# A change to a kernel

A Trainium2 kernel in Tile for eight cores. Each change is traced through the code before it is run; then its result is given, and at the end why.

## The inputs

From the reference program:

~~~python
kernel_name = 'mk_adj_preln_d2_adj_512_12f1bc'
~~~

The reference program's inputs, by name, type and shape, before any split over the cores:

~~~text
x: bfloat16 [64, 256, 512]
adj: bfloat16 [256, 256]
L0_gnn_Wq: bfloat16 [512, 512]
L0_gnn_bq: bfloat16 [512]
L0_gnn_Wk: bfloat16 [512, 512]
L0_gnn_bk: bfloat16 [512]
L0_gnn_Wv: bfloat16 [512, 512]
L0_gnn_bv: bfloat16 [512]
L1_gnn_Wq: bfloat16 [512, 512]
L1_gnn_Wk: bfloat16 [512, 512]
L1_gnn_Wv: bfloat16 [512, 512]
~~~

## The kernel

This version passes the check below.

~~~python
from concourse import mybir
from concourse.libnrt import PhysicalAddress, logical_to_physical_core_id
from concourse.kernels.custom_comms.operand import get_peer_info
from concourse.masks import make_identity
BF = mybir.dt.bfloat16
F32 = mybir.dt.float32
I32 = mybir.dt.int32
ALU = mybir.AluOpType
ACTF = mybir.ActivationFunctionType
ET = mybir.EngineType
NB = 8
EPS = 1e-5
L_MIN, L_MAX = 1e-15, 1e15
def input_shard_spec():
    return {"x": (("core_a", "core_b", "hbm"), None, None)}
def kernel(tc, ins, outs):
    nc = tc.nc
    x, adj, out = ins["x"], ins["adj"], outs[0]
    pieces = [(b, 0, 2, 0, 512) for b in range(NB - 3)]
    pieces += [
        (b, t, t + 1, c, c + 256) for b in (NB - 3, NB - 2) for t in (0, 1) for c in (0, 256)
    ]
    pieces += [(NB - 1, t, t + 1, c, c + 256) for c in (0, 256) for t in (0, 1)]
    with (
        tc.sbuf_pool(name="const", bufs=1) as cp,
        tc.sbuf_pool(name="work", bufs=3) as wp,
        tc.sbuf_pool(name="xin", bufs=8) as xin,
        tc.sbuf_pool(name="xs", bufs=3) as xp,
        tc.sbuf_pool(name="pt", bufs=8) as ptp,
        tc.sbuf_pool(name="exact", bufs=2) as exp,
        tc.sbuf_pool(name="small", bufs=8) as sp,
        tc.psum_pool(name="pp", bufs=3) as pp,
        tc.psum_pool(name="pscore", bufs=4) as psp,
        tc.psum_pool(name="pav", bufs=1) as pav,
        tc.sbuf_pool(name="gather", bufs=1) as gp,
    ):
      recv = []
      for i, (b, lo, hi, c0, c1) in enumerate(pieces):
        size = (hi - lo) * (c1 - c0)
        if b < NB - 3:
            recv.append(nc.dram_tensor(f"recv{i}", [128, 7, size], BF))
        else:
            recv.append(gp.tile([128, 7, size], BF, name=f"recv{i}"))
      srecv = nc.dram_tensor("srecv", [NB, 128, 7, 1024], BF)
      flags = gp.tile([1, 8, 128], BF, name="flags")
      with tc.collective(
            replica_groups=[list(range(8))], shared_outs=[r[:] for r in recv] + [srecv[:], flags[:]],
            sems=len(pieces) + 2
      ) as cc:
        xt = {}
        def load_x(b):
            t = xin.tile([128, 2, 512], BF, name="xt")
            nc.sync.dma_start(out=t[:], in_=x[b].rearrange("(p t) d -> p t d", t=2))
            xt[b] = t
        def load_w(name, eng):
            t = cp.tile([128, 4, 512], BF, name="w_" + name)
            eng.dma_start(out=t[:], in_=ins[name].rearrange("(k p) e -> p k e", p=128))
            return t
        w1q = cp.tile([128, 4, 512], BF, name="w1q")
        w1k = cp.tile([128, 4, 512], BF, name="w1k")
        def load_w1(t, name, e, eng):
            eng.dma_start(out=t[:, e, :], in_=ins[name][e * 128 : e * 128 + 128, :])
        load_w1(w1k, "L1_gnn_Wk", 0, nc.sync)
        load_w1(w1q, "L1_gnn_Wq", 0, nc.scalar)
        xt[0] = xin.tile([128, 2, 512], BF, name="xt")
        for t in range(2):
            nc.sync.dma_start(
                out=xt[0][:, t, :], in_=x[0].rearrange("(p t) d -> p t d", t=2)[:, t, :]
            )
        load_w1(w1q, "L1_gnn_Wq", 1, nc.scalar)
        nc.scalar.dma_start(
            out=w1q[:, 2:4, :], in_=ins["L1_gnn_Wq"][256:512, :].rearrange("(k p) e -> p k e", p=128)
        )
        for e in range(1, 4):
            load_w1(w1k, "L1_gnn_Wk", e, nc.sync)
        ident = cp.tile([128, 128], BF, name="ident")
        make_identity(nc, ident[:])
        mhalf = cp.tile([128, 2], F32, name="mhalf")
        nc.vector.memset(mhalf[:], -0.5)
        ones = cp.tile([128, 1], BF, name="ones")
        nc.vector.memset(ones[:], 1.0)
        wq = load_w("L0_gnn_Wq", nc.sync)
        wk = load_w("L0_gnn_Wk", nc.sync)
        bqT = cp.tile([128, 4], BF, name="bqT")
        bkT = cp.tile([128, 4], BF, name="bkT")
        nc.scalar.dma_start(out=bqT[:], in_=ins["L0_gnn_bq"].rearrange("(k p) -> p k", p=128), allow_slow_non_contiguous=True)
        nc.scalar.dma_start(out=bkT[:], in_=ins["L0_gnn_bk"].rearrange("(k p) -> p k", p=128), allow_slow_non_contiguous=True)
        wv = load_w("L0_gnn_Wv", nc.sync)
        adjraw = cp.tile([128, 2, 256], BF, name="adjraw")
        nc.sync.dma_start(out=adjraw[:], in_=adj.rearrange("(p t) n -> p t n", t=2))
        load_x(1)
        w1v = load_w("L1_gnn_Wv", nc.sync)
        bvb = cp.tile([128, 512], BF, name="bvb")
        nc.sync.dma_start(out=bvb[:], in_=ins["L0_gnn_bv"][None, :].broadcast_to([128, 512]))
        for b in range(2, NB):
            load_x(b)
        sums = cp.tile([128, NB, 4, 2, 2], F32, name="sums")
        adjN = cp.tile([128, 2, 256], BF, name="adjN")
        maskT = cp.tile([128, 2, 256], BF, name="maskT")
        NV = 3
        vaug = [cp.tile([128, 2, 8, 65], BF, name=f"vaug{i}") for i in range(NV)]
        amat = cp.tile([128, 4, 512], BF, name="amat")
        wvT = cp.tile([128, 4, 512], BF, name="wvT")
        for v in vaug:
            nc.gpsimd.memset(v[:, :, :, 64:65], 1.0)
        def prep_adj():
            for t in range(2):
                nc.gpsimd.tensor_copy(
                    adjN[:, t, :].rearrange("p (s q) -> p s q", s=2),
                    adjraw[:, t, :].rearrange("p (q s) -> p s q", s=2),
                )
        def prep_mask():
            ps = pp.tile([128, 1024], BF, name="pb")
            for tj in range(2):
                for ti in range(2):
                    nc.tensor.transpose(
                        ps[:, tj * 256 + ti * 128 : tj * 256 + ti * 128 + 128],
                        adjN[:, ti, tj * 128 : tj * 128 + 128],
                        ident[:],
                    )
            nc.vector.tensor_scalar(
                maskT[:].rearrange("p a b -> p (a b)"), ps[:, 0:512], 0.0, None, ALU.not_equal
            )
        pa = []
        def prep_A(es):
            if not pa:
                pa.extend(psp.tile([128, 512], F32, name="sc") for _ in range(4))
            for e in es:
                for k in range(4):
                    nc.tensor.matmul(
                        pa[k][:], lhsT=w1q[:, e, k * 128 : k * 128 + 128], rhs=w1k[:, e, :],
                        start=e == 0, stop=e == 3,
                    )
        def ev_A():
            for k in range(4):
                nc.scalar.copy(amat[:, k, :], pa[k][:])
        def prep_wv(half):
            ps = pp.tile([128, 1024], BF, name="pb")
            for kk in range(2):
                for e in range(4):
                    k = half * 2 + kk
                    nc.tensor.transpose(
                        ps[:, kk * 512 + e * 128 : kk * 512 + e * 128 + 128],
                        w1v[:, e, k * 128 : k * 128 + 128],
                        ident[:],
                    )
            nc.scalar.copy(
                wvT[:, half * 2 : half * 2 + 2, :].rearrange("p a b -> p (a b)"), ps[:]
            )
        hT = {}
        lns = {}
        def ln_stat(src, key, b, t):
            if t == 0:
                lns[key, b] = (
                    sp.tile([128, 2, 6], F32, name="st"),
                    sp.tile([128, 2, 2], F32, name="mv"),
                    sp.tile([128, 2], F32, name="rs"),
                    wp.tile([128, 2, 512], BF, name="xn"),
                )
            nc.vector.bn_stats(out=lns[key, b][0][:, t, :], in_=src[:, t, :])
        def ln_rstd(key, b):
            st, mv, rs, _ = lns[key, b]
            for t in range(2):
                nc.vector.bn_aggr(out=mv[:, t, :], in_=st[:, t, :])
            nc.vector.tensor_scalar(rs[:], mv[:, :, 1], EPS, None, ALU.add)
            nc.gpsimd.tensor_tensor(rs[:], rs[:], mhalf[:], ALU.pow)
        def ln_norm(src, key, b):
            _, mv, rs, xn = lns[key, b]
            for t in range(2):
                nc.vector.tensor_scalar(
                    xn[:, t, :], src[:, t, :], mv[:, t, 0:1], rs[:, t : t + 1], ALU.subtract, ALU.mult
                )
        def tr(key, b):
            xn = lns[key, b][3]
            h = wp.tile([128, 4, 256], BF, name="hT" + key)
            hT[key, b] = h
            if (key, b) == ("b", NB - 1):
                for kk in range(2):
                    ps = psp.tile([128, 2, 256], BF, name="sc")
                    for k in range(2):
                        for t in range(2):
                            nc.tensor.transpose(
                                ps[:, k, t * 128 : t * 128 + 128],
                                xn[:, t, kk * 256 + k * 128 : kk * 256 + k * 128 + 128],
                                ident[:],
                            )
                    if kk == 0:
                        nc.vector.tensor_scalar(h[:, 0:2, :], ps[:], 0.0, None, ALU.max)
                    else:
                        nc.scalar.activation(h[:, 2:4, :], ps[:], ACTF.Relu)
                return
            ps = pp.tile([128, 1024], BF, name="pb")
            for k in range(4):
                for t in range(2):
                    nc.tensor.transpose(
                        ps[:, k * 256 + t * 128 : k * 256 + t * 128 + 128],
                        xn[:, t, k * 128 : k * 128 + 128],
                        ident[:],
                    )
            nc.vector.tensor_scalar(
                h[:].rearrange("p k c -> p (k c)"), ps[:], 0.0, None, ALU.max
            )
        qT, kT, xb, x1, uT, v1 = {}, {}, {}, {}, {}, {}
        def xbias(b):
            xb[b] = xp.tile([128, 2, 512], BF, name="xb")
            for t in range(2):
                nc.gpsimd.tensor_tensor(xb[b][:, t, :], xt[b][:, t, :], bvb[:], ALU.add)
        def Q(b):
            def qk(w, store, name, bias, ep):
                def f():
                    if ep == 0:
                        store[b] = wp.tile([128, 4, 256], BF, name=name)
                    h = hT["a", b]
                    ps = pp.tile([128, 2, 256], F32, name="pb")
                    for ee in range(2):
                        e = ep * 2 + ee
                        for k in range(4):
                            nc.tensor.matmul(
                                ps[:, ee, :], lhsT=w[:, k, e * 128 : e * 128 + 128], rhs=h[:, k, :],
                                start=k == 0, stop=k == 3,
                            )
                    if w is wq and b < 2:
                        nc.vector.tensor_tensor(
                            store[b][:, ep * 2 : ep * 2 + 2, :], ps[:],
                            bias[:, ep * 2 : ep * 2 + 2, None].broadcast_to([128, 2, 256]), ALU.add,
                        )
                        return
                    for ee in range(2):
                        e = ep * 2 + ee
                        nc.scalar.activation(
                            store[b][:, e, :], ps[:, ee, :], ACTF.Identity, bias=bias[:, e : e + 1]
                        )
                return f
            def vv(t):
                def f():
                    h = hT["a", b]
                    ps = pp.tile([128, 512], F32, name="pb")
                    for k in range(4):
                        nc.tensor.matmul(
                            ps[:], lhsT=h[:, k, t * 128 : t * 128 + 128], rhs=wv[:, k, :],
                            start=k == 0, stop=k == 3,
                        )
                    nc.scalar.copy(
                        vaug[b % NV][:, t, :, 0:64], ps[:].rearrange("p (h d) -> p h d", h=8)
                    )
                return f
            return [
                qk(wq, qT, "qT", bqT, 0), qk(wk, kT, "kT", bkT, 0), vv(0), vv(1),
                qk(wq, qT, "qT", bqT, 1), qk(wk, kT, "kT", bkT, 1),
            ]
        ptile, ys = {}, {}
        def S(b, hp):
            ps = [psp.tile([128, 2, 256], F32, name="sc") for _ in range(2)]
            pt = [ptp.tile([128, 512], BF, name="pt") for _ in range(2)]
            ptile[b, hp] = pt
            for jt in range(2):
                for hf in range(2):
                    r = slice(hf * 64, hf * 64 + 64)
                    nc.tensor.matmul(
                        ps[hf][:, jt, :],
                        lhsT=kT[b][r, hp, jt * 128 : jt * 128 + 128],
                        rhs=qT[b][r, hp, :],
                        start=True, stop=True,
                    )
            for hf in range(2):
                nc.scalar.activation(
                    pt[hf][:], ps[hf][:].rearrange("p a b -> p (a b)"), ACTF.Exp, scale=0.125
                )
        def M(b, hp, halves=(0, 1), eng=nc.vector):
            pt = ptile[b, hp]
            for hf in halves:
                eng.tensor_tensor(
                    pt[hf][:], pt[hf][:], maskT[:].rearrange("p a b -> p (a b)"), ALU.mult
                )
        def V(b, hp, alt=False):
            if hp == 0:
                ys[b] = wp.tile([128, 2, 512], BF, name="y")
            y, pt = ys[b], ptile[b, hp]
            pool, name = (psp, "sc") if alt else (pav, "po")
            po = pool.tile([128, 2, 2, 65], F32, name=name)
            for hf in range(2):
                for it in range(2):
                    for jt in range(2):
                        nc.tensor.matmul(
                            po[:, it, hf, :],
                            lhsT=pt[hf][:, jt * 256 + it * 128 : jt * 256 + it * 128 + 128],
                            rhs=vaug[b % NV][:, jt, hp * 2 + hf, :],
                            start=jt == 0, stop=jt == 1,
                        )
            rl = sums[:, b, hp, :, :]
            nc.vector.reciprocal(rl, po[:, :, :, 64])
            nc.vector.tensor_tensor(
                y[:, :, hp * 128 : hp * 128 + 128].rearrange("p t (h d) -> p t h d", h=2),
                po[:, :, :, 0:64],
                rl[:, :, :, None].broadcast_to([128, 2, 2, 64]),
                ALU.mult,
            )
            if hp == 3:
                x1[b] = xp.tile([128, 2, 512], BF, name="x1")
                eng = nc.vector if b >= NB - 2 else nc.gpsimd
                for t in range(2):
                    eng.tensor_tensor(x1[b][:, t, :], y[:, t, :], xb[b][:, t, :], ALU.add)
                    if b == NB - 1:
                        ln_stat(x1[b], "b", b, t)
        def U(b):
            def uu(ep):
                def f():
                    if ep == 0:
                        uT[b] = wp.tile([128, 4, 256], BF, name="uT")
                    h = hT["b", b]
                    if b == NB - 1 and ep == 1:
                        for e in (2, 3):
                            ps = pp.tile([128, 256], F32, name="pb")
                            for k in range(4):
                                nc.tensor.matmul(
                                    ps[:], lhsT=amat[:, k, e * 128 : e * 128 + 128], rhs=h[:, k, :],
                                    start=k == 0, stop=k == 3,
                                )
                            nc.scalar.copy(uT[b][:, e, :], ps[:])
                        return
                    ps = pp.tile([128, 2, 256], F32, name="pb")
                    for ee in range(2):
                        e = ep * 2 + ee
                        for k in range(4):
                            nc.tensor.matmul(
                                ps[:, ee, :], lhsT=amat[:, k, e * 128 : e * 128 + 128], rhs=h[:, k, :],
                                start=k == 0, stop=k == 3,
                            )
                    nc.scalar.copy(uT[b][:, ep * 2 : ep * 2 + 2, :], ps[:])
                return f
            def vv(t):
                def f():
                    if t == 0:
                        v1[b] = wp.tile([128, 2, 512], BF, name="v1")
                    h = hT["b", b]
                    ps = pp.tile([128, 512], F32, name="pb")
                    for k in range(4):
                        nc.tensor.matmul(
                            ps[:], lhsT=h[:, k, t * 128 : t * 128 + 128], rhs=wvT[:, k, :],
                            start=k == 0, stop=k == 3,
                        )
                    nc.scalar.copy(v1[b][:, t, :], ps[:])
                return f
            return [uu(0), uu(1), vv(0), vv(1)]
        def R(b):
            s = {}
            def rel():
                h = hT["b", b]
                s["rel"] = wp.tile([128, 2, 256], BF, name="rel")
                ps = pp.tile([128, 2, 256], F32, name="pb")
                for mt in range(2):
                    for k in range(4):
                        nc.tensor.matmul(
                            ps[:, mt, :], lhsT=h[:, k, mt * 128 : mt * 128 + 128], rhs=uT[b][:, k, :],
                            start=k == 0, stop=k == 3,
                        )
                nc.vector.tensor_tensor(s["rel"][:], ps[:], adjN[:], ALU.mult)
            def sq():
                s["sq"] = wp.tile([128, 2, 256], BF, name="sq")
                if b >= NB - 2:
                    nc.vector.tensor_tensor(s["sq"][:], s["rel"][:], s["rel"][:], ALU.mult)
                    return
                nc.scalar.square(s["sq"][:], s["rel"][:])
            def nr():
                sq = s["sq"]
                nr = pav.tile([128, 2], F32, name="po")
                for nt in range(2):
                    for mt in range(2):
                        nc.tensor.matmul(
                            nr[:, nt : nt + 1], lhsT=sq[:, mt, nt * 128 : nt * 128 + 128], rhs=ones[:],
                            start=mt == 0, stop=mt == 1,
                        )
                rn = sp.tile([128, 2], F32, name="rn")
                nc.vector.tensor_copy(rn[:], nr[:])
                nc.gpsimd.tensor_tensor(rn[:], rn[:], mhalf[:], ALU.pow)
                s["rn"] = rn
                s["x2"] = xp.tile([128, 2, 512], BF, name="x2")
            def out(nt, alt=False):
                s.setdefault("po", [])
                pool, name = (psp, "sc") if alt else (pp, "pb")
                po = pool.tile([128, 512], F32, name=name)
                for mt in range(2):
                    nc.tensor.matmul(
                        po[:], lhsT=s["rel"][:, mt, nt * 128 : nt * 128 + 128], rhs=v1[b][:, mt, :],
                        start=mt == 0, stop=mt == 1,
                    )
                s["po"].append(po)
            vps = {}
            def v_part(c, mt):
                if not v1.get(b):
                    v1[b] = wp.tile([128, 2, 512], BF, name="v1")
                if mt == 0:
                    vps[c] = pp.tile([128, 2, 256], F32, name="pb")
                h = hT["b", b]
                for k in range(4):
                    nc.tensor.matmul(
                        vps[c][:, mt, :], lhsT=h[:, k, mt * 128 : mt * 128 + 128],
                        rhs=wvT[:, k, c : c + 256], start=k == 0, stop=k == 3,
                    )
                nc.scalar.copy(v1[b][:, mt, c : c + 256], vps[c][:, mt, :])
            def out_cols(c, nt):
                po = psp.tile([128, 256], F32, name="sc")
                for mt in range(2):
                    nc.tensor.matmul(
                        po[:], lhsT=s["rel"][:, mt, nt * 128 : nt * 128 + 128],
                        rhs=v1[b][:, mt, c : c + 256], start=mt == 0, stop=mt == 1,
                    )
                nc.vector.scalar_tensor_tensor(
                    s["x2"][:, nt, c : c + 256], po[:], s["rn"][:, nt : nt + 1],
                    x1[b][:, nt, c : c + 256], ALU.mult, ALU.add,
                )
            def rel_cols(n):
                if n == 0:
                    s["rel"] = wp.tile([128, 2, 256], BF, name="rel")
                    s["sq"] = wp.tile([128, 2, 256], BF, name="sq")
                    s["rn"] = sp.tile([128, 2], F32, name="rn")
                    s["x2"] = xp.tile([128, 2, 512], BF, name="x2")
                h, c = hT["b", b], slice(n * 128, n * 128 + 128)
                ps = psp.tile([128, 2, 128], F32, name="sc")
                for mt in range(2):
                    for k in range(4):
                        nc.tensor.matmul(
                            ps[:, mt, :], lhsT=h[:, k, mt * 128 : mt * 128 + 128],
                            rhs=uT[b][:, k, c], start=k == 0, stop=k == 3,
                        )
                nc.vector.tensor_tensor(s["rel"][:, :, c], ps[:], adjN[:, :, c], ALU.mult)
            def nr_cols(n):
                pool, name = (pav, "po") if n == 0 else (psp, "sc")
                nr, rn = pool.tile([128, 1], F32, name=name), s["rn"][:, n : n + 1]
                for mt in range(2):
                    nc.tensor.matmul(
                        nr[:], lhsT=s["sq"][:, mt, n * 128 : n * 128 + 128], rhs=ones[:],
                        start=mt == 0, stop=mt == 1,
                    )
                nc.vector.tensor_copy(rn, nr[:])
                nc.gpsimd.tensor_tensor(rn, rn, mhalf[:, 0:1], ALU.pow)
            def sq_cols(n):
                rel, sq = (s[x][:, :, n * 128 : n * 128 + 128] for x in ("rel", "sq"))
                nc.vector.tensor_tensor(sq, rel, rel, ALU.mult)
            def res(nt, c0=0, c1=512):
                nc.vector.scalar_tensor_tensor(
                    s["x2"][:, nt, c0:c1], s["po"][nt][:, c0:c1], s["rn"][:, nt : nt + 1],
                    x1[b][:, nt, c0:c1], ALU.mult, ALU.add,
                )
            def res_pool(nt):
                tmp = cp.tile([128, 512], F32, name=f"tmp{nt}")
                nc.scalar.activation(
                    tmp[:], s["po"][nt][:], ACTF.Copy, scale=s["rn"][:, nt : nt + 1]
                )
                nc.gpsimd.tensor_tensor(s["x2"][:, nt, :], tmp[:], x1[b][:, nt, :], ALU.add)
            def send_x2(ts=(0, 1)):
                ship([i for i, p in enumerate(pieces) if p[0] == b and p[1] in ts], s["x2"])
            return {
                "rel": rel, "sq": sq, "nr": nr, "out": out, "res": res, "res_pool": res_pool,
                "v_part": v_part, "out_cols": out_cols, "rel_cols": rel_cols, "nr_cols": nr_cols, "sq_cols": sq_cols, "ship": send_x2, "x2": lambda: s["x2"],
            }
        def arriving(arm):
            total = 0
            for s in range(1, 8):
                sa = PhysicalAddress.from_phys(logical_to_physical_core_id(arm.logical + s))
                total += bin(get_peer_info(sa, arm.pa).peer_dma_mask).count("1")
            return total
        def send(arm, dst, src, sem):
            ta = PhysicalAddress.from_phys(logical_to_physical_core_id(arm.logical - arm.logical % 8))
            cc.remote_dma(
                dst, src, remote_sem=cc.sems[sem], pid=ta.pnc, routing_id=ta.rid,
                dma_engine_mask=get_peer_info(arm.pa, ta).peer_dma_mask,
            )
        def ship(ids, x2):
            eng = [ET.Pool, ET.SP]
            last = pieces[ids[0]][0] == NB - 1
            for arm in tc.SwitchCoreId(eng + [ET.Activation] * last, n=128):
                r = arm.logical % 8
                if r == 0:
                    outv = out[pieces[ids[0]][0]].rearrange("(p t) d -> p t d", t=2)
                    if last:
                        nc.scalar.dma_start(out=outv[:, :, 0:256], in_=x2[:, :, 0:256])
                    else:
                        nc.sync.dma_start(out=outv, in_=x2[:])
                for i in ids:
                    b, lo, hi, c0, c1 = pieces[i]
                    src = x2[:, lo:hi, c0:c1]
                    outv = out.rearrange("(r b) (p t) d -> b p r t d", b=NB, t=2)[b]
                    if r == 0:
                        if i == 0:
                            cc.wait_entry_barrier(synchronizes=[recv[i][:]])
                        cc.wait_inc(cc.sems[i], arriving(arm), acquire=[recv[i][:]])
                        nc.sync.dma_start(
                            out=outv[:, 1:8, lo:hi, c0:c1],
                            in_=recv[i][:].rearrange("p r (t f) -> p r t f", t=hi - lo),
                        )
                        if last and i == ids[0]:
                            nc.sync.dma_start(
                                out=outv[:, 0, :, 256:512], in_=x2[:, :, 256:512]
                            )
                    else:
                        send(
                            arm, recv[i][:, r - 1, :].rearrange("p (t d) -> p t d", t=hi - lo), src, i
                        )
        bad = cp.tile([1, 1], I32, name="bad")
        def check_sums():
            flat = sums[:].rearrange("p b h t f -> p (b h t f)")
            off = cp.tile([128, 128], F32, name="off")
            offb = cp.tile([128, 128], BF, name="offb")
            nc.gpsimd.tensor_scalar(
                off[:], flat, 1.0 / L_MAX, 1.0 / L_MIN, ALU.max, ALU.min
            )
            nc.gpsimd.tensor_tensor(off[:], flat, off[:], ALU.subtract)
            nc.gpsimd.tensor_tensor(offb[:], off[:], off[:], ALU.mult)
            return offb
        def count_sums(offb):
            tot = psp.tile([1, 128], F32, name="sc")
            nc.tensor.matmul(tot[:], lhsT=ones[:], rhs=offb[:], start=True, stop=True)
            mine = cp.tile([1, 128], BF, name="mine")
            nc.vector.tensor_scalar(mine[:], tot[:], 0.0, None, ALU.is_equal)
            return mine
        def share_flag(mine):
            inc = cc.remote_dma_broadcast_einops(
                flags[:], mine[:], remote_sem=cc.sems[len(pieces)], repeat="R p f -> S p R f"
            )
            cc.wait_inc(cc.sems[len(pieces)], inc, acquire=[flags[:]])
        def read_flag():
            fs = sp.tile([1, 1], F32, name="fs")
            nc.vector.reduce_sum(fs[:], flags[:].rearrange("p r f -> p (r f)"), axis=mybir.AxisListType.X)
            nc.vector.tensor_copy(bad[:], fs[:])
        def exact_attention(b):
            y = ys[b] = wp.tile([128, 2, 512], BF, name="y")
            for h in range(8):
                r = slice(h % 2 * 64, h % 2 * 64 + 64)
                for it in range(2):
                    ps = psp.tile([128, 256], F32, name="sc")
                    nc.tensor.matmul(
                        ps[:], lhsT=qT[b][r, h // 2, it * 128 : it * 128 + 128],
                        rhs=kT[b][r, h // 2, :], start=True, stop=True,
                    )
                    sc = exp.tile([128, 256], F32, name="sf")
                    nc.vector.scalar_tensor_tensor(
                        sc[:], ps[:], 0.125, negm[:, it, :], ALU.mult, ALU.add
                    )
                    m = sp.tile([128, 1], F32, name="mx")
                    nc.vector.reduce_max(m[:], sc[:], axis=mybir.AxisListType.X)
                    nc.vector.tensor_scalar(m[:], m[:], -1.0, None, ALU.mult)
                    pe = exp.tile([128, 256], BF, name="pe")
                    nc.scalar.activation(pe[:], sc[:], ACTF.Exp, bias=m[:])
                    tp = psp.tile([128, 2, 128], BF, name="sc")
                    for jt in range(2):
                        nc.tensor.transpose(tp[:, jt, :], pe[:, jt * 128 : jt * 128 + 128], ident[:])
                    pT = exp.tile([128, 2, 128], BF, name="pT")
                    nc.vector.tensor_copy(pT[:], tp[:])
                    po = pav.tile([128, 65], F32, name="po")
                    for jt in range(2):
                        nc.tensor.matmul(
                            po[:], lhsT=pT[:, jt, :], rhs=vaug[b % NV][:, jt, h, :],
                            start=jt == 0, stop=jt == 1,
                        )
                    rl = sp.tile([128, 1], F32, name="rl")
                    nc.vector.reciprocal(rl[:], po[:, 64:65])
                    nc.vector.tensor_scalar(
                        y[:, it, h * 64 : h * 64 + 64], po[:, 0:64], rl[:], None, ALU.mult
                    )
            x1[b] = xp.tile([128, 2, 512], BF, name="x1")
            nc.vector.tensor_tensor(x1[b][:], y[:], xb[b][:], ALU.add)
        negm = cp.tile([128, 2, 256], F32, name="negm")
        def exact():
            nc.vector.tensor_scalar(negm[:], adjN[:], 0.0, -1e9, ALU.is_equal, ALU.mult)
            for b in range(NB):
                ln_stat(xt[b], "a", b, 0)
                ln_stat(xt[b], "a", b, 1)
                ln_rstd("a", b)
                ln_norm(xt[b], "a", b)
                tr("a", b)
                run(Q(b))
                xbias(b)
                exact_attention(b)
                ln_stat(x1[b], "b", b, 0)
                ln_stat(x1[b], "b", b, 1)
                ln_rstd("b", b)
                ln_norm(x1[b], "b", b)
                tr("b", b)
                run(U(b))
                r = R(b)
                r["rel"]()
                r["sq"]()
                r["nr"]()
                for nt in range(2):
                    r["out"](nt)
                    r["res"](nt)
                ship_exact(b, r["x2"]())
            collect_exact()
        def ship_exact(b, x2):
            for arm in tc.SwitchCoreId([ET.Pool, ET.SP], n=128):
                r = arm.logical % 8
                if r == 0:
                    nc.sync.dma_start(
                        out=out[b].rearrange("(p t) d -> p t d", t=2), in_=x2[:]
                    )
                else:
                    send(arm, srecv[b][:, r - 1, :], x2[:].rearrange("p t d -> p (t d)"), len(pieces) + 1)
        def collect_exact():
            outv = out.rearrange("(r b) (p t) d -> b p r (t d)", b=NB, t=2)
            for arm in tc.SwitchCoreId([ET.Pool, ET.SP], n=128):
                if arm.logical % 8 == 0:
                    cc.wait_inc(cc.sems[len(pieces) + 1], NB * arriving(arm), acquire=[srecv[:]])
                    for b in range(NB):
                        nc.sync.dma_start(out=outv[b][:, 1:8, :], in_=srecv[b])
        def run(us):
            for u in us:
                u()
        L = NB - 1
        with tc.manual_schedule(engines={ET.PE, ET.DVE, ET.Activation, ET.Pool}):
            junk = cp.tile([128, 512], BF, name="junk")
            nc.vector.memset(junk[:], 0.5)
            warm = pp.tile([128, 512], F32, name="pb")
            for _ in range(6):
                nc.tensor.matmul(warm[:], lhsT=junk[:, 0:128], rhs=junk[:], start=True, stop=True)
            ln_stat(xt[0], "a", 0, 0)
            ln_stat(xt[0], "a", 0, 1)
            ln_rstd("a", 0)
            ln_norm(xt[0], "a", 0)
            prep_adj()
            prep_A(range(3))
            tr("a", 0)
            prep_A([3])
            ev_A()
            q = Q(0)
            run(q[:2])
            ln_stat(xt[1], "a", 1, 0)
            q[2]()
            ln_stat(xt[1], "a", 1, 1)
            ln_rstd("a", 1)
            q[3]()
            prep_mask()
            S(0, 0)
            S(0, 1)
            ln_norm(xt[1], "a", 1)
            q[4]()
            tr("a", 1)
            M(0, 0)
            q[5]()
            M(0, 1)
            xbias(0)
            R_ = {b: R(b) for b in range(NB)}
            q = Q(1)
            V(0, 0)
            q[0]()
            ln_stat(xt[2], "a", 2, 0)
            q[1]()
            V(0, 1)
            S(0, 2)
            S(0, 3)
            ln_stat(xt[2], "a", 2, 1)
            ln_rstd("a", 2)
            q[2]()
            M(0, 2)
            prep_wv(0)
            M(0, 3)
            V(0, 2)
            ln_norm(xt[2], "a", 2)
            q[3]()
            xbias(1)
            V(0, 3)
            S(1, 0)
            S(1, 1)
            prep_wv(1)
            q[4]()
            tr("a", 2)
            M(1, 0)
            q[5]()
            M(1, 1)
            for i in range(1, NB - 2):
                q, u = Q(i + 1), U(i - 1) if i else None
                a, b, r = i + 2, i - 1, R_.get(i - 2)
                fa, fb = a < NB, b >= 0
                if r:
                    V(i, 0)
                    r["rel"]()
                    q[0]()
                    V(i, 1)
                    r["sq"]()
                    q[1]()
                else:
                    q[0]()
                    ln_stat(x1[0], "b", 0, 0)
                    V(i, 0)
                    q[1]()
                    ln_stat(x1[0], "b", 0, 1)
                    ln_rstd("b", 0)
                    V(i, 1)
                if fb:
                    ln_norm(x1[b], "b", b)
                S(i, 2)
                S(i, 3)
                if r:
                    r["nr"]()
                    r["out"](0)
                    r["out"](1)
                q[2]()
                if r:
                    r["res"](0)
                    r["res"](1)
                M(i, 2)
                if fb:
                    tr("b", b)
                else:
                    prep_wv(0)
                q[3]()
                M(i, 3)
                if r:
                    r["ship"]()
                V(i, 2)
                if fb:
                    u[0]()
                else:
                    prep_wv(1)
                if fa:
                    ln_stat(xt[a], "a", a, 0)
                V(i, 3)
                q[4]()
                if fa:
                    ln_stat(xt[a], "a", a, 1)
                    ln_rstd("a", a)
                q[5]()
                if fb:
                    u[1]()
                if fa:
                    ln_norm(xt[a], "a", a)
                xbias(i + 1)
                S(i + 1, 0)
                S(i + 1, 1)
                ln_stat(x1[i], "b", i, 0)
                if fb:
                    u[2]()
                M(i + 1, 0)
                if fa:
                    tr("a", a)
                ln_stat(x1[i], "b", i, 1)
                ln_rstd("b", i)
                if fb:
                    u[3]()
                M(i + 1, 1)
            q, u, r, r1, r2 = Q(L), U(L - 2), R_[L - 3], R_[L - 2], R_[L - 1]
            i = L - 1
            V(i, 0)
            r["rel"]()
            ln_norm(x1[i - 1], "b", i - 1)
            q[0]()
            V(i, 1)
            r["sq"]()
            q[1]()
            tr("b", i - 1)
            S(i, 2)
            S(i, 3)
            r["nr"]()
            r["out"](0)
            r["out"](1)
            u[0]()
            r["res"](0)
            r["res"](1)
            M(i, 2)
            q[4]()
            M(i, 3)
            r["ship"]()
            xbias(L)
            V(i, 2)
            q[5]()
            V(i, 3)
            u[1]()
            S(L, 0)
            S(L, 1)
            ln_stat(x1[i], "b", i, 0)
            ln_stat(x1[i], "b", i, 1)
            ln_rstd("b", i)
            u[2]()
            u[3]()
            M(L, 0)
            M(L, 1)
            r1["rel"]()
            r1["sq"]()
            S(L, 2)
            S(L, 3)
            ln_norm(x1[i], "b", i)
            q[2]()
            r1["nr"]()
            q[3]()
            tr("b", i)
            M(L, 3, eng=nc.gpsimd)
            M(L, 2)
            r1["out"](0, True)
            r1["out"](1, True)
            r1["res_pool"](0)
            r1["res_pool"](1)
            V(L, 0, True)
            V(L, 1, True)
            r1["ship"]()
            u = U(i)
            V(L, 2)
            u[0]()
            V(L, 3, True)
            ok = check_sums()
            u[1]()
            ln_rstd("b", L)
            u[2]()
            r2["rel"]()
            r2["sq"]()
            ln_norm(x1[L], "b", L)
            u[3]()
            r2["nr"]()
            mine = count_sums(ok)
            r2["out"](0, True)
            tr("b", L)
            r2["out"](1, True)
            for nt in range(2):
                for c in (0, 256):
                    r2["res"](nt, c, c + 256)
            share_flag(mine)
            r2["ship"]()
            u, r = U(L), R_[L]
            u[0]()
            u[1]()
            r["v_part"](0, 0)
            r["rel_cols"](0)
            r["sq_cols"](0)
            r["rel_cols"](1)
            r["v_part"](0, 1)
            r["nr_cols"](0)
            r["sq_cols"](1)
            r["v_part"](256, 0)
            r["out_cols"](0, 0)
            r["nr_cols"](1)
            r["out_cols"](0, 1)
            r["v_part"](256, 1)
            r["out_cols"](256, 0)
            r["out_cols"](256, 1)
            r["ship"]()
            read_flag()
        flag = nc.values_load(bad[:])
        with tc.If(flag < 8 * 128):
            exact()
~~~

## The check

Each version is built for the chip and then run in the instruction-level simulator with its race detector on. The run must end, and the outputs must be finite and agree with the reference within bounds. A version can fail by a data race, a semaphore race, a deadlock, NaN or inf, wrong values, a read of memory that it has not written, or a refusal by the build. The simulator fills memory that was never written with NaN and refuses most reads of bytes that still belong to an earlier tile. Tile gives a tile its slot at its first write; tiles of one tag take their slots in the order in which the code first writes them, while other ready work may be reordered; a deadlock over slots is found when the kernel is built.

## Change 1, to the kernel above

~~~diff
--- before.py
+++ after.py
@@ -89,7 +89,6 @@
         adjraw = cp.tile([128, 2, 256], BF, name="adjraw")
         nc.sync.dma_start(out=adjraw[:], in_=adj.rearrange("(p t) n -> p t n", t=2))
         load_x(1)
-        w1v = load_w("L1_gnn_Wv", nc.sync)
         bvb = cp.tile([128, 512], BF, name="bvb")
         nc.sync.dma_start(out=bvb[:], in_=ins["L0_gnn_bv"][None, :].broadcast_to([128, 512]))
         for b in range(2, NB):
@@ -101,6 +100,7 @@
         vaug = [cp.tile([128, 2, 8, 65], BF, name=f"vaug{i}") for i in range(NV)]
         amat = cp.tile([128, 4, 512], BF, name="amat")
         wvT = cp.tile([128, 4, 512], BF, name="wvT")
+        nc.sync.dma_start_transpose(out=wvT[:], in_=ins["L1_gnn_Wv"][:, :])
         for v in vaug:
             nc.gpsimd.memset(v[:, :, :, 64:65], 1.0)
         def prep_adj():
@@ -134,19 +134,6 @@
         def ev_A():
             for k in range(4):
                 nc.scalar.copy(amat[:, k, :], pa[k][:])
-        def prep_wv(half):
-            ps = pp.tile([128, 1024], BF, name="pb")
-            for kk in range(2):
-                for e in range(4):
-                    k = half * 2 + kk
-                    nc.tensor.transpose(
-                        ps[:, kk * 512 + e * 128 : kk * 512 + e * 128 + 128],
-                        w1v[:, e, k * 128 : k * 128 + 128],
-                        ident[:],
-                    )
-            nc.scalar.copy(
-                wvT[:, half * 2 : half * 2 + 2, :].rearrange("p a b -> p (a b)"), ps[:]
-            )
         hT = {}
         lns = {}
         def ln_stat(src, key, b, t):
@@ -652,7 +639,6 @@
             ln_rstd("a", 2)
             q[2]()
             M(0, 2)
-            prep_wv(0)
             M(0, 3)
             V(0, 2)
             ln_norm(xt[2], "a", 2)
@@ -661,7 +647,6 @@
             V(0, 3)
             S(1, 0)
             S(1, 1)
-            prep_wv(1)
             q[4]()
             tr("a", 2)
             M(1, 0)
@@ -701,8 +686,6 @@
                 M(i, 2)
                 if fb:
                     tr("b", b)
-                else:
-                    prep_wv(0)
                 q[3]()
                 M(i, 3)
                 if r:
@@ -710,8 +693,6 @@
                 V(i, 2)
                 if fb:
                     u[0]()
-                else:
-                    prep_wv(1)
                 if fa:
                     ln_stat(xt[a], "a", a, 0)
                 V(i, 3)
@@ -825,8 +806,8 @@
             r["nr_cols"](0)
             r["sq_cols"](1)
             r["v_part"](256, 0)
+            r["nr_cols"](1)
             r["out_cols"](0, 0)
-            r["nr_cols"](1)
             r["out_cols"](0, 1)
             r["v_part"](256, 1)
             r["out_cols"](256, 0)
~~~

### Trace

1. The hunks, in order.
 - Hunk 1 drops `w1v = load_w("L1_gnn_Wv", nc.sync)`: one bf16 tile [128, 4, 512] in `const` and one load on the sync queue.
 - Hunk 2 adds `nc.sync.dma_start_transpose(out=wvT[:], in_=ins["L1_gnn_Wv"][:, :])` after the `wvT` tile call: DRAM [512, 512] to SBUF [128, 4, 512].
 - Hunk 3 deletes `prep_wv`, which held a `pb` PSUM tile, eight PE transposes and one ScalarE copy per half.
 - Hunks 4 and 5 delete `prep_wv(0)` and `prep_wv(1)` in the prologue.
 - Hunks 6 and 7 delete the `else` calls in the loop.
 - Hunk 8 moves `r["nr_cols"](1)` ahead of `r["out_cols"](0, 0)`: tag `sc` in `psp`, and `s["rn"]` column 1.

2. Leftover names. `w1v` was read only in `prep_wv`, and `prep_wv` was called at four places, all deleted. The remaining names `wvT`, `ident` and `psp` still exist. The loop is `for i in range(1, NB - 2)`, so i is 1 to 5 and `b = i - 1` is 0 to 4. `fb` is therefore true on every trip, and the deleted `else` branches never ran. Only the two prologue calls were live.

3. Required layout of `wvT`. Before, with `w1v[p, e, d] = Wv[e*128+p, d]`, the transpose wrote `wvT[p, k, e*128+q] = Wv[e*128+q, k*128+p]`. That is row k*128+p of the transpose of Wv, column n, with n from 0 to 511. Example: `wvT[5, 2, 130]` held `Wv[130, 261]`.
 The new operand has 512 input columns, to be spread over 128 partitions and four blocks, with 512 input rows as the last output dim. Does the block index go outside the partition, giving column k*128+p, or inside, giving p*4+k? The output's last dim of 512 matches the input's row count. A transpose that lays 128 columns on the partitions per block gives k*128+p, which is the old layout. The expansion inside `dma_start_transpose` is not printed, so this stays a residual risk; under the block reading the values agree exactly, since a transpose moves bf16 values without arithmetic.

4. Legality of the new operand. The Trainium skill's page on DMA asks for an HWDGE issuer, an SBUF destination, a 2-byte dtype, a partition dim that is a multiple of 16 and 32-byte alignment.
 - The issuer is `nc.sync`, an HWDGE queue.
 - The destination is a `const` SBUF tile with 128 partitions; each block starts at a multiple of 512*2 = 1024 bytes within the tile.
 - The DRAM source was loaded by sync into a BF tile before. HWDGE cannot cast, so the source must already be bf16 despite the `setup_float32` name.
 - No accumulate or cast is asked for. This line is legal by every printed constraint.

5. Descriptor count. A transpose of 512 KiB on the crossbar works in tiles of 16 rows by 128 columns at the smallest; 512 by 512 exceeds that in both dims, so the small-input fallback to element strides does not apply. The 65,535 limit is not approached in that form.

6. Other transposing streams. `dma_start_transpose` appears once. No other queue transposes by DMA, since all other transposes are `nc.tensor.transpose`. The silent corruption of two streams cannot arise.

7. Transpose beside remote writes. The DMA page warns of a hard hang when a crossbar transpose is in flight with remote writes that arrive on or leave the core. Who could overlap here? The transpose is issued among the input loads, behind `load_x(7)` on the sync queue. The first sends come in `r["ship"]()` for batch 0 at i = 2, from Pool, far later on the same core. Tile serializes a transpose against remote-DMA sends, so a local send waits for it.
 Could a write arrive at core 0 while core 0 still transposes? Cores 1 to 7 send to the group's first core. For the first five batches the target `recv[i]` is DRAM, and core 0 itself sends nothing by `send`. The hang needs a cycle of remote writes. The only writes that leave core 0 by `remote_dma_broadcast_einops` come in `share_flag`, after its own R(6) outputs, which read `v1[6]` and so `wvT`; hence after its transpose. No cycle through core 0 with its transpose in flight exists.
 Among the other cores the flag broadcast is the only mutual traffic, and each core sends it after its own `wvT` reads in program order on PE; count_sums' matmul follows `u[2]` of earlier batches on PE, which read `wvT`. A cycle of cores needs a transpose in flight on each core together with a write it sends, and that is ruled out by these reads.

8. Who orders the first read of `wvT`? The first reader is `U(0)`'s `vv(0)`, `rhs=wvT[:, k, :]`, called as `u[2]()` at i = 1. The dependency from DMA write to matmul read is on the tile `wvT`, written by one instruction and tracked by Tile. Under `manual_schedule` the PE order is fixed, but the sync engine is not in its set; the DMA is emitted earlier and depends on no PE work, so PE waits on a DMA that always finishes. `exact()` reads the same tile later. No unwritten region remains: 4*512 columns on 128 partitions are all covered by 512*512 elements.

9. Removed PSUM users. Each `prep_wv` took one `pb` slot of three and freed it after the ScalarE copy. Removing two allocations shifts the rotation. Could the shift starve a later holder? The longest holders of `pb` are the two `r["out"]` tiles, held until `res(0)` and `res(1)`; between them and `res` in the loop `q[2]()` takes the third slot. At i = 2, `out(0)`, `out(1)` and `q[2]` total three, and all three are released by DVE and ScalarE instructions that need no further `pb` tile. In the tail, `v_part(0, 0)` keeps `vps[0]` until `v_part(0, 1)`, and `vps[256]` follows: at most two slots beside released `uu` tiles. No cycle.

10. The moved `nr_cols(1)`. The PE order becomes `nr_cols(0)`, `v_part(256, 0)`, `nr_cols(1)`, `out_cols(0, 0)`. `nr_cols(1)` reads `s["sq"]` columns 128 to 255, written by `sq_cols(1)`, which precedes it on DVE. Its `sc` tile [128, 1] is now first-written before `out_cols(0, 0)`'s. Four `sc` slots exist; the earlier `rel_cols` tiles are released by DVE multiplies already issued.
 On DVE, the copy of `rn` column 1 now precedes the multiply-add of `out_cols(0, 0)`. That multiply-add needs `rn` column 0, made by Pool's `pow` after `nr_cols(0)`. Pool handles column 0 and then column 1, in the DVE copies' order. DVE never waits on Pool for something behind its own later instruction. `out_cols(0, 1)` still follows the column 1 `pow`. The `nr_cols` and `out_cols` groups each have their own PSUM tile, so no start flag of theirs clears another group's bits. The swap is harmless.

11. Space. `const` loses 128 partitions by 4 KiB and gains nothing, so the SBUF total falls.

12. Weighing. The moved `nr_cols(1)` and the removed blocks close by the lines quoted. The riskiest new access is the transposing DMA into `wvT`: its operands meet the printed constraints, its read is ordered by the tile dependency, and its layout agrees with `wvT[p, k, n] = Wv[n, k*128+p]` under the block reading. What remains is the unprinted 3-D expansion, which could give a refusal or a permuted layout. The forecast is a pass with that reservation.

Verdict before the run: it passes the check (chance of passing: 66 in 100).

### Result

The version failed with a data race.

~~~text
   bass_rust.RaceCondition: Serialization hazard on a cycle of cores: each core sends the next a remote DMA, all can be in flight at once, and on each core one crossbar transpose can be in flight together with the DMA that arrives and the one it sends.
   core 0 > core 1: I-141 (complete once core 1's semaphore $255 >= 10); core 1's transpose I-200 (complete once core 1's semaphore $131 >= 48)
   core 1 > core 0: I-141 (complete once core 0's semaphore $255 >= 16); core 0's transpose I-200 (complete once core 0's semaphore $131 >= 48)
~~~

## Trying a fix

The message pairs one remote DMA per direction, I-141, with each core's transpose I-200. I-141 completes at core 1's `$255 >= 10` for 0 > 1, and at core 0's `$255 >= 16` for 1 > 0; each transpose completes at its own core's `$131 >= 48`. I-141 is numbered before I-200, while `share_flag` and every `ship` are written after it, so I-141 is likely the ready signal that `tc.collective` sends on entry. Step 7 counted only the kernel's own sends. The added `dma_start_transpose` stands inside the collective: a core has signalled, its signal may still be in flight, a peer's may arrive, and its transpose starts. A repair must finish each transpose before that core's first remote write. Tracing it ahead of `tc.collective` does so, since Tile holds a later send for an earlier transpose.

~~~diff
--- before.py
+++ after.py
@@ -44,4 +44,6 @@
       srecv = nc.dram_tensor("srecv", [NB, 128, 7, 1024], BF)
       flags = gp.tile([1, 8, 128], BF, name="flags")
+      wvT = cp.tile([128, 4, 512], BF, name="wvT")
+      nc.sync.dma_start_transpose(out=wvT[:], in_=ins["L1_gnn_Wv"][:, :])
       with tc.collective(
             replica_groups=[list(range(8))], shared_outs=[r[:] for r in recv] + [srecv[:], flags[:]],
@@ -100,6 +102,4 @@
         vaug = [cp.tile([128, 2, 8, 65], BF, name=f"vaug{i}") for i in range(NV)]
         amat = cp.tile([128, 4, 512], BF, name="amat")
-        wvT = cp.tile([128, 4, 512], BF, name="wvT")
-        nc.sync.dma_start_transpose(out=wvT[:], in_=ins["L1_gnn_Wv"][:, :])
         for v in vaug:
             nc.gpsimd.memset(v[:, :, :, 64:65], 1.0)
~~~

With the transpose traced first, the entry signal and all later sends should wait for its local completion, so no core has a transpose and an outgoing write in flight together. The tile, its size and its readers stay the same, and the transpose depends on no peer, so no wait cycle is added. The risks are that the entry signal is exempt from this serialization, and that the race report hid a wrong block layout in `wvT`. A pass is somewhat likelier than not. Chance of passing: 66 in 100.

The patched version passed the check.

The run confirms that tracing the transpose before `tc.collective` clears the report, and that the outputs, with the block layout of `wvT`, agree; the patched version was not run on a chip. It cures the fault and gives up overlap of the transpose with entry traffic. Naming I-141 stays an inference. "A repair must finish each transpose" first is too strong: one core of each cycle is enough, and holding its transpose until the arriving or the leaving writes have landed also breaks the cycle. Moving `nr_cols(1)` was not tested alone.

## Why change 1 failed

The deciding rule is on the Trainium skill's page on debugging hangs: remote writes that close a cycle of cores, with a crossbar transpose in flight on each core beside the write that arrives and the one that leaves, can time out every DMA ring of the core. Writes that only raise a semaphore count.

Before the change `w1v` came in by a plain load and `prep_wv` transposed it on TensorE into PSUM, so no crossbar transpose existed to meet the entry traffic.

A chip could hang: the page reports a hard hang measured on trn2, with DMAs between the SBUFs of two cores in both directions, and gives the condition on cycles as a working model. The message calls it a race, the page a hang.

The trace in hindsight. Step 7 went wrong. It raised the right hazard, then closed it with "Among the other cores the flag broadcast is the only mutual traffic" and "No cycle through core 0 with its transpose in flight exists." The printed `with tc.collective(` over `replica_groups=[list(range(8))]`, with `cc.wait_entry_barrier(synchronizes=[recv[i][:]])`, implies traffic between cores at entry.

It also took a local send waiting for a transpose as protection. That holds only for sends traced after the transpose, as in the patched version. A write traced before it may still be in flight to the peer when the transpose starts.

One reason in step 7 is false too: the broadcast is not held by "its own R(6) outputs", since `mine = count_sums(ok)` precedes `r2["out"](0, True)` and the broadcast reads only `mine`. Earlier `u[2]()` reads of `wvT` on PE do precede the `count_sums` matmul, so the flag broadcast still stays clear.

Step 8's "a DMA that always finishes" assumed away this very hang. Step 12's "What remains is the unprinted 3-D expansion" is false for the same reason. The layout that it doubted was right, and the place of the transpose was the open risk.

To carry over. When a change adds a crossbar DMA transpose to a kernel with a collective, list every remote write that arrives or leaves, the collective's own entry signals and semaphore-only writes included, and find what orders the transpose against the arriving or the leaving ones on some core of each cycle. The same page also names cycles of SEngines, which need their own check.
